# A change to a kernel

A Trainium2 kernel in raw Bass. Each change is traced through the code before it is run; then its result is given, and at the end why.

## The inputs

From the reference program:

~~~python
kernel_name = 'mk_perceiver_d1_seqx_r4_c85bb1'
~~~

The reference program's inputs, by name, type and shape:

~~~text
x: float32 [32, 64, 512]
ctx_2048: float32 [32, 256, 512]
mask_BxSx4224_bf0: bool [32, 64, 1056]
L0_xattn_wq: float32 [512, 512]
L0_xattn_wk: float32 [512, 512]
L0_xattn_wv: float32 [512, 512]
L0_xattn_wo: float32 [512, 512]
L0_attn_W_Q: float32 [16, 512, 128]
L0_attn_b_Q: float32 [16, 128]
L0_attn_W_K: float32 [16, 512, 128]
L0_attn_b_K: float32 [16, 128]
L0_attn_W_V: float32 [16, 512, 128]
L0_attn_b_V: float32 [16, 128]
L0_attn_W_O: float32 [16, 128, 512]
L0_attn_b_O: float32 [512]
L0_ffn_gate_up_packed: int32 [2816, 64]
L0_ffn_gate_up_scales: float16 [4, 2816]
L0_ffn_down_packed: int32 [512, 176]
L0_ffn_down_scales: float16 [11, 512]
~~~

## The kernel

This version passes the check below. Parts that the changes do not touch are left out, as marked.

~~~python
from contextlib import ExitStack
import concourse.bass as bass
from concourse import mybir
F32 = mybir.dt.float32
F16 = mybir.dt.float16
I32 = mybir.dt.int32
ALU = mybir.AluOpType
ACT = mybir.ActivationFunctionType
P = 128
B, S, D = 32, 64, 512
KV = 256
TOK = B * S
TILE = 512
NT = TOK // TILE
TT = TILE // P
KD = D // P
HEADS, DH = 16, 128
HALF = DH // 2
PAIRS = HEADS // 2
FF = 1408
FB = FF // P
LN_EPS = 1e-5
RMS_EPS = 1e-6
LOWEST = -3.0e38
XS = 2.0 ** 8
WS = 2.0 ** 11
AS = 2.0 ** 6
XATTN_SCALE = float(D) ** -0.5
HEAD_SCALE = float(DH) ** -0.5
RSQRT_MAGIC = 0x5F3759DF
class Banks:
    def __init__(self, nc, ctx, name, before, body):
        self.filled = [ctx.enter_context(nc.semaphore(f"{name}_bank{b}_filled")) for b in range(8)]
        self.moved = [ctx.enter_context(nc.semaphore(f"{name}_bank{b}_moved")) for b in range(8)]
        self.ahead, self.uses, self.at = [0] * 8, [0] * 8, {}
        for unit, bank in before:
            self.at["before", unit] = (bank, self.ahead[bank])
            self.ahead[bank] += 1
        for unit, bank in body:
            self.at["body", unit] = (bank, self.uses[bank])
            self.uses[bank] += 1
    def place(self, t, unit):
        if t is None:
            return self.at["before", unit]
        bank, k = self.at["body", unit]
        return bank, t * self.uses[bank] + (self.ahead[bank] + k)
    def bank(self, t, unit):
        return self.place(t, unit)[0]
    def wait_room(self, pe, t, unit):
        bank, earlier = self.place(t, unit)
        if not (isinstance(earlier, int) and earlier == 0):
            pe.wait_ge(self.moved[bank], earlier)
    def wait_filled(self, eng, t, unit):
        bank, earlier = self.place(t, unit)
        eng.wait_ge(self.filled[bank], earlier + 1)
    def wait_moved(self, eng, t, unit):
        bank, earlier = self.place(t, unit)
        eng.wait_ge(self.moved[bank], earlier + 1)
    def before(self, t, unit):
        bank, k = self.at["body", unit]
        behind = self.ahead[bank] + k + 1 - self.uses[bank]
        assert behind >= 0
        return bank, t * self.uses[bank] + behind
    def wait_filled_before(self, eng, t, unit):
        bank, count = self.before(t, unit)
        eng.wait_ge(self.filled[bank], count)
    def wait_moved_before(self, eng, t, unit):
        bank, count = self.before(t, unit)
        eng.wait_ge(self.moved[bank], count)
    def fills(self, ins, t, unit):
        ins.then_inc(self.filled[self.bank(t, unit)], 1)
    def moves(self, ins, t, unit):
        ins.then_inc(self.moved[self.bank(t, unit)], 1)
ROOT_STEPS = 2 + 9
RMS_STEPS = 1 + ROOT_STEPS
def inverse_root(dve, stat, done):
    var, half, y, y2 = stat["var"], stat["half"], stat["y"], stat["y2"]
    done(dve.tensor_scalar(half[:, :], var[:, :].bitcast(I32), 1, None, ALU.logical_shift_right))
    done(dve.tensor_scalar(y[:, :].bitcast(I32), half[:, :], -1, RSQRT_MAGIC, ALU.mult, ALU.add))
    for _ in range(3):
# ... lines 81 to 87 stand in the diff
        dve.wait_ge(step, t * steps + n[0])
        if not isinstance(t, int):
            dve.nop(nofuse=True)
    def done(ins, wait=True):
        ins.then_inc(step, 1)
        n[0] += 1
        if wait:
            all_done()
    if 1 in parts:
        for i in range(blocks):
# ... lines 98 to 118 stand in the diff
        (lh, ll), (rh, rl) = left[i], right[i]
        pe.matmul(out, lh, rh, start=(first and i == 0), stop=False)
        pe.matmul(out, lh, rl, start=False, stop=False)
        last = pe.matmul(out, ll, rh, start=False, stop=(final and i == k - 1))
    return last
def stat_buffers(sb):
    return {"six": sb("ln_six", [P, TT, 6], F32), "meanvar": sb("ln_meanvar", [P, TT, 2], F32),
            "var": sb("ln_var", [P, TT], F32), "half": sb("ln_half", [P, TT], I32),
            "y": sb("ln_y", [P, TT], F32), "y2": sb("ln_y2", [P, TT], F32)}
HALF_TILE = 2 * P
NH = TOK // HALF_TILE
def xattn_phase(nc, psum, ident, x_rows, ctx_kv, ctx_t, wq, wk, wv, wo, own_new, identity, x1_rows, w_hi, w_lo, w_rows, xn, stat,
                head_weights, hqk_hi, hqk_lo, mask_loaded_x1_stored):
    with ExitStack() as ctx:
        def sb(name, shape, dt):
            return ctx.enter_context(nc.sbuf_tensor("xa_" + name, shape, dt))
        def sem(name):
            return ctx.enter_context(nc.semaphore("xa_" + name))
        xt_hi, xt_lo = sb("xt_hi", [P, 2, KD, HALF_TILE], F16), sb("xt_lo", [P, 2, KD, HALF_TILE], F16)
        q_t, k_t = sb("q_t", [P, 2, KD, HALF_TILE], F32), sb("k_t", [P, 2, KD, HALF_TILE], F32)
        v_new = sb("v_new", [P, 2, D], F32)
        kv = sb("kv", [P, 2, 4, D], F32)
# ... lines 141 to 149 left out
        rows_loaded = [sem("rows0_loaded"), sem("rows1_loaded")]
        x_loaded, res_loaded = [sem("x0_loaded"), sem("x1_loaded")], [sem("res0_loaded"), sem("res1_loaded")]
        first_x1_loaded = sem("first_x1_loaded")
        kv_loaded, kv_t_loaded = [sem(f"kv{p}_loaded") for p in range(2)], [sem(f"kv_t{p}_loaded") for p in range(2)]
        w_hi_done, w_lo_done = sem("w_hi_done"), sem("w_lo_done")
        head_hi_done, head_lo_done = sem("head_hi_done"), sem("head_lo_done")
        ln_step, xn_ready, xt_hi_done = sem("ln_step"), sem("xn_ready"), sem("xt_hi_done")
        x1_ln_step, x1_ready = sem("x1_ln_step"), sem("x1_ready")
        low_top_ready, exp_done = sem("low_top_ready"), sem("exp_done")
        inv_ready, att_hi_done = sem("inv_ready"), sem("att_hi_done")
        identity_loaded = sem("identity_loaded")
        x1_stored = [sem("even_x1_stored"), sem("odd_x1_stored")]
        turn_x = [(("x", i), 6 + i) for i in range(2)]
        before = turn_x + [(("q", i), 2 + i) for i in range(2)] + [(("k", i), 6 + i) for i in range(2)] + \
# ... lines 164 to 169 left out
        banks = Banks(nc, ctx, "xa", before, body)
# ... lines 171 to 176 left out
        def psum_of(t, unit, n=512):
            return psum[:, banks.bank(t, unit), 0:n]
        def rows_of(tensor, first, n):
            return tensor[first:first + n, :].rearrange("(b p) d -> p b d", p=P)
        def block_of(i):
            return slice(i * P, (i + 1) * P)
        block = ctx.enter_context(nc.Block())
        @block.sync
        def _(sp):
            def load_x(j):
                sp.dma_start(xn[:, 2 * (j % 2):2 * (j % 2) + 2, :], rows_of(x_rows, j * HALF_TILE, HALF_TILE)).then_inc(x_loaded[j % 2], 16)
            def load_weight(i, w):
                sp.dma_start(w_rows[:, i % 2, :].rearrange("p (b d) -> p b d", d=D), rows_of(w, 0, D)).then_inc(rows_loaded[i % 2], 16)
# ... lines 190 to 216 left out
            for j in range(NH):
                last_tile = j == NH - 1
# ... lines 219 to 256 left out
        def _(pe):
            def turn_xn(j):
                pe.wait_ge(xn_ready, 2 * j + 2)
                for i in range(2):
                    t, unit = turned(j, i)
                    banks.wait_room(pe, t, unit)
                    for k in range(2):
                        for b in range(2):
                            last = pe.transpose(psum[:, banks.bank(t, unit), (2 * k + b) * P:(2 * k + b + 1) * P],
                                                xn[:, 2 * (j % 2) + b, block_of(2 * i + k)], ident[:, :])
                    banks.fills(last, t, unit)
# ... lines 268 to 347 left out
            for j in range(NH):
                last_tile = j == NH - 1
# ... lines 350 to 379 left out
        def _(act):
# ... lines 381 to 391 left out
            def move_qk(j, w, i):
                t, unit = made(j, "qk"[w], i)
                to = (q_t, k_t)[w]
# ... lines 395 to 412 left out
            for j in range(NH):
                last_tile = j == NH - 1
# ... lines 415 to 443 left out
            def normalize(j):
                dve.wait_ge(x_loaded[j % 2], 16 * (j // 2 + 1))
                at = slice(2 * (j % 2), 2 * (j % 2) + 2)
                layernorm(dve, j, xn[:, at, :], xn[:, at, :], stat, ln_step, xn_ready, blocks=2)
# ... lines 448 to 509 left out
                    banks.moves(dve.scalar_tensor_tensor(att_lo[:, p, :, :].rearrange("p a b -> p (a b)"), psum_of(j, ("turn", p)), AS,
                                                         att_hi[:, p, :, :].rearrange("p a b -> p (a b)"), ALU.mult, ALU.subtract),
                                j, ("turn", p))
# ... lines 513 to 533 left out
    def bank(self, unit):
        return self.where[unit][0]
    def earlier(self, runs, unit):
        bank, count = self.where[unit]
# ... lines 538 to 541 left out
    def wait_room(self, pe, runs, unit):
        n = self.earlier(runs, unit)
        if not (isinstance(n, int) and n == 0):
            pe.wait_ge(self.moved[self.bank(unit)], n)
    def wait_filled(self, eng, runs, unit):
        eng.wait_ge(self.filled[self.bank(unit)], self.earlier(runs, unit) + 1)
    def wait_moved(self, eng, runs, unit):
        eng.wait_ge(self.moved[self.bank(unit)], self.earlier(runs, unit) + 1)
    def fills(self, ins, unit):
        ins.then_inc(self.filled[self.bank(unit)], 1)
    def moves(self, ins, unit):
        ins.then_inc(self.moved[self.bank(unit)], 1)
# ... lines 554 to 557 left out
        flat = hqk_lo[:, :, :].rearrange("p a n -> p (a n)")
        at = [0]
# ... lines 560 to 563 left out
        self.x2 = hqk_hi[:, :, :].rearrange("p a n -> p (a n)").bitcast(F32).rearrange("p (b d) -> p b d", d=D)
# ... lines 565 to 586 left out
        last = pe.matmul(out, z_lo[:, i, at], wo_hi[:, head, :], start=False, stop=(head == HEADS - 1))
# ... lines 588 to 591 left out
def heads_phase(nc, psum, ident, x1_rows, xn, stat, head_weights, hqk_hi, hqk_lo, w_rows, b_q, b_k, b_v,
                rope_cos, rope_sin, causal, w_o, wo_hi, wo_lo, z_scratch, first_z, x1_stored, small_loaded_z_stored,
                early, early_sems, b_o, shifts, gu_scales, gu_codes):
    with ExitStack() as ctx:
        def sb(name, shape, dt):
            return ctx.enter_context(nc.sbuf_tensor("hd_" + name, shape, dt))
        def sem(name):
            return ctx.enter_context(nc.semaphore("hd_" + name))
# ... lines 600 to 602 left out
        xt_hi, xt_lo = sb("xt_hi", [P, KD, TILE], F16), sb("xt_lo", [P, KD, TILE], F16)
# ... lines 604 to 619 left out
        ln_step, xn_ready, xt_hi_done = sem("ln_step"), sem("xn_ready"), sem("xt_hi_done")
# ... lines 621 to 624 left out
        banks = Sections(nc, ctx, "hd", {
            "turn": [(("x", k), k) for k in range(KD)],
            "proj": [(("q", 0), 0), (("q", 1), 1), (("k", 0), 2), (("k", 1), 3), (("v", 0), 6), (("v", 1), 7)],
            "att": [("scores", 4), ("probs", 5), (("z", 0), 0), (("z", 1), 1)],
            "last": [("last_scores", 2), ("last_probs", 3), (("last_z", 0), 0), (("last_z", 1), 1)] +
                    [(("merge", i), MERGE_BANKS[0] + i) for i in range(TT)],
        })
        def psum_of(unit):
            return psum[:, banks.bank(unit), :]
# ... lines 634 to 654 left out
            def tile(t, last_tile):
                step(Step(t * PAIRS, t + 1, 0, 1, first_of=None if last_tile else t))
                on_the_side(t, last_tile)
                with eng.Fori(1, PAIRS - 1) as n:
                    step(Step(t * PAIRS + n, t + 1, n, n + 1))
                if not last_tile:
                    step(Step(t * PAIRS + (PAIRS - 1), t + 1, PAIRS - 1, 0, turn_next=True))
# ... lines 662 to 667 left out
        def _(sp):
# ... lines 669 to 699 left out
            def step(s):
# ... lines 701 to 718 left out
        def _(pool):
            def step(s):
# ... lines 721 to 737 left out
        def _(pe):
            def turn_xn(runs, nth):
                if nth is not None:
                    pe.wait_ge(xn_ready, nth * TT)
                for k in range(KD):
                    banks.wait_room(pe, runs, ("x", k))
                    for i in range(TT):
                        last = pe.transpose(psum_of(("x", k))[:, i * P:(i + 1) * P], xn[:, i, k * P:(k + 1) * P], ident[:, :])
                    banks.fills(last, ("x", k))
# ... lines 747 to 750 left out
            def project(s, w, half):
                unit = ("qk"[w], half)
                banks.wait_room(pe, s.runs_proj, unit)
                pair = s.next_pair
# ... lines 755 to 760 left out
            def step(s):
# ... lines 762 to 825 left out
        def _(act):
            def first_halves(runs):
                for k in range(KD):
                    banks.wait_filled(act, runs, ("x", k))
                    act.activation(xt_hi[:, k, :], psum_of(("x", k)), ACT.Copy).then_inc(xt_hi_done, 1)
            first_halves({})
            for k in range(KD):
                if k >= 2:
                    act.wait_ge(loaded[k % 2], 16)
                act.activation(wv_hi[:, k, :], w_rows[:, k % 2, :], ACT.Copy, scale=WS).then_inc(w_hi_done, 1)
            def step(s):
                if s.turn_next:
                    first_halves(s.runs_turn)
                if s.att:
                    act.wait_ge(low_top_ready, s.a + 1)
                    for n in range(SEQS):
                        last = act.activation(probs[:, n, :], probs[:, n, :], ACT.Exp, bias=low_top[:, n:n + 1],
                                              scale=HEAD_SCALE, accum_out=total[:, n:n + 1])
# ... lines 844 to 850 left out
                    for h in range(2):
# ... lines 852 to 855 left out
                        act.activation(z_hi[:, h, :], psum_of((s.z, h)), ACT.Identity,
                                       bias=bias_v[:, bass.ds(s.pair * 2 + h, 1)]).then_inc(z_hi_done, 1)
                if s.proj:
                    for half in range(2):
                        unit = ("v", half)
                        banks.wait_filled(act, s.runs_proj, unit)
                        banks.moves(act.activation(v[:, 2 * half:2 * half + 2, :].rearrange("p i d -> p (i d)"), psum_of(unit), ACT.Copy,
                                                   scale=AS / (XS * WS)), unit)
            act.wait_ge(bias_scaled, 2)
            act.wait_ge(zeros_set, 1)
            def on_the_side(t, last_tile):
                act.wait_ge(loaded[0], t * 16 + 32)
                act.activation(w_rows[:, 0, :], w_rows[:, 0, :], ACT.Copy, scale=WS).then_inc(wo_scaled, 1)
                act.wait_ge(wo_scaled, t + 1)
                act.activation(wo_hi[:, bass.ds(t * 4, 4), :].rearrange("p n m -> p (n m)"), w_rows[:, 0, :],
                               ACT.Copy).then_inc(wo_hi_done, 1)
            for_each_step(nc.scalar, on_the_side, step)
        @block.vector
        def _(dve):
            def second_halves(runs, nth):
                for k in range(KD):
                    dve.wait_ge(xt_hi_done, nth * KD + (k + 1))
                    banks.moves(dve.tensor_tensor(xt_lo[:, k, :], psum_of(("x", k)), xt_hi[:, k, :], ALU.subtract), ("x", k))
            second_halves({}, 0)
            for k in range(KD):
                dve.wait_ge(w_hi_done, k + 1)
                dve.scalar_tensor_tensor(wv_lo[:, k, :], w_rows[:, k % 2, :], WS, wv_hi[:, k, :],
                                         ALU.mult, ALU.subtract).then_inc(w_lo_done, 1)
            dve.wait_ge(small_loaded_z_stored, 16 * HEADS_SMALL)
            dve.tensor_scalar(bias[:, :, :, :].rearrange("p a b q -> p (a b q)"), bias[:, :, :, :].rearrange("p a b q -> p (a b q)"),
                              XS * WS, None, ALU.mult).then_inc(bias_scaled, 1)
            dve.tensor_scalar(bias_v[:, :], bias_v[:, :], AS, None, ALU.mult).then_inc(bias_scaled, 1)
            dve.wait_ge(bias_scaled, 2)
            dve.memset(probs_t[:, :, :, :], 0.0).then_inc(zeros_set, 1)
            def by_sequence(ap):
                return ap.rearrange("p (s n) -> p s n", n=S)
            def table(t):
# ... lines 893 to 899 stand in the diff
                    banks.wait_filled(dve, s.runs_proj, unit)
                    for tab, slot in (first, second):
                        last = dve.scalar_tensor_tensor(by_sequence(products[:, w, slot, :]), by_sequence(psum_of(unit)),
                                                        bias[:, w, half, bass.ds(s.next_pair, 1)], table(tab), ALU.add, ALU.mult)
                    banks.moves(last, unit)
                banks.wait_moved(dve, s.runs_proj, ("qk"[w], 1))
                dve.tensor_tensor(rotated[HALF:P, w, 0, :], products[0:HALF, w, 1, :], products[0:HALF, w, 3, :], ALU.add)
                dve.tensor_tensor(rotated[0:HALF, w, 1, :], products[HALF:P, w, 0, :], products[HALF:P, w, 2, :],
                                  ALU.subtract).then_inc(added_dve, 1)
            def step(s):
                if s.turn_next:
                    second_halves(s.runs_turn, s.turns)
                if s.att:
                    banks.wait_filled(dve, s.runs_scores, s.scores)
                    dve.nop(nofuse=True)
                    for n in range(SEQS):
                        last = dve.tensor_tensor_reduce(probs[:, n, :], psum_of(s.scores)[:, n * S:(n + 1) * S], mask[:, :], 1.0, LOWEST,
                                                        ALU.add, ALU.max, top[:, n:n + 1])
                    banks.moves(last, s.scores)
                    banks.wait_moved(dve, s.runs_scores, s.scores)
                    dve.tensor_scalar(low_top[:, :], top[:, :], -HEAD_SCALE, None, ALU.mult).then_inc(low_top_ready, 1)
# ... lines 921 to 923 left out
                    dve.tensor_tensor(probs[:, :, :], probs[:, :, :], inv_total[:, :].unsqueeze(2).broadcast_to([P, SEQS, S]),
                                      ALU.mult).then_inc(probs_ready, 1)
# ... lines 926 to 939 left out
FS = 2.0 ** 6
HS = 1.0 / FS
FP4_AS_F16 = 2.0 ** 14
GU = 2 * FF
# ... lines 944 to 954 left out
def merge_phase(nc, psum, z_scratch, x1_rows, wo_hi, wo_lo, gu_codes, down_codes, down_scales,
                first_z, z_stored, early, early_sems, xn, stat, gu, gu_scale, down_hi, down_lo):
    with ExitStack() as ctx:
        def sb(name, shape, dt):
            return ctx.enter_context(nc.sbuf_tensor("mg_" + name, shape, dt))
        def sem(name):
            return ctx.enter_context(nc.semaphore("mg_" + name))
        z_pairs, x2 = (first_z, early.second_z), early.x2
# ... lines 963 to 969 left out
        gu_loaded = [sem("gu0_loaded"), sem("gu1_loaded")]
        down_loaded, step, gu_decoded = sem("down_loaded"), sem("step"), sem("gu_decoded")
        hi_done, lo_done, value_ready = sem("hi_done"), sem("lo_done"), sem("value_ready")
        x1_loaded, x1_ready = sem("x1_loaded"), sem("x1_ready")
        z_loaded = [sem("z0_loaded"), sem("z1_loaded")]
        z_used = [sem("z0_used"), sem("z1_used")]
        merged, added, ln_step, xn_ready = sem("merged"), sem("added"), sem("ln_step"), sem("xn_ready")
# ... lines 977 to 980 left out
        jobs = []
# ... lines 982 to 988 left out
        def _(sp):
# ... lines 990 to 1020 left out
        def _(pool):
# ... lines 1022 to 1031 left out
        def _(pe):
# ... lines 1033 to 1048 left out
        def _(act):
            for n, (_, _, _, hi, _) in enumerate(jobs):
                act.wait_ge(value_ready, n + 1)
                act.activation(hi, value[:, n % 2, 0:hi.shape[-1]], ACT.Copy).then_inc(hi_done, 1)
        @block.vector
        def _(dve):
            steps = [0]
            def last(ins):
                steps[0] += 1
                ins.then_inc(step, 1)
                dve.wait_ge(step, steps[0])
# ... lines 1060 to 1078 left out
            def decode(job):
# ... lines 1080 to 1083 left out
                c, bit, scale, hi, lo = jobs[job]
# ... lines 1085 to 1094 left out
                dve.scalar_tensor_tensor(value[:, job % 2, 0:w], as_f16, FP4_AS_F16 * FS, scale, ALU.mult, ALU.mult).then_inc(value_ready, 1)
            def add(t, i):
# ... lines 1097 to 1101 left out
                dve.wait_ge(x1_ready, b + 1)
                dve.scalar_tensor_tensor(x2[:, b, :], psum[:, bank_of(t, i), :], ZW_UNSCALE, x2[:, b, :], ALU.mult, ALU.add).then_inc(added, 1)
            pieces = len(gu_jobs) + len(jobs)
            share = -(-pieces // (NT * TT))
            for b in range(NT * TT):
                for n in range(b * share, min((b + 1) * share, pieces)):
                    if n < len(gu_jobs):
                        decode_gu(n)
                    else:
                        decode(n - len(gu_jobs))
                add(b // TT, b % TT)
# ... lines 1113 to 1119 stand in the diff
        def sem(name):
            return ctx.enter_context(nc.semaphore("ff_" + name))
        UNITS, SLOTS = 2 * FB, 5
        xt_hi, xt_lo = sb("xt_hi", [P, KD, TILE], F16), sb("xt_lo", [P, KD, TILE], F16)
        part = sb("part", [P, SLOTS, 2, TILE], F32)
        gate = sb("gate", [P, 2, TILE], F32)
# ... lines 1126 to 1317 stand in the diff
    z = nc.dram_tensor("z_scratch", (2, HEADS, DH, TOK), F16).ap()
    with ExitStack() as ctx:
        psum = ctx.enter_context(nc.psum_tensor("psum", [P, 8, 512], F32))
        ident = ctx.enter_context(nc.sbuf_tensor("ident", [P, P], F32))
        x1_stored, z_stored = ctx.enter_context(nc.semaphore("x1_stored")), ctx.enter_context(nc.semaphore("z_stored"))
        def sb(name, shape, dt):
            return ctx.enter_context(nc.sbuf_tensor(name, shape, dt))
        wo_hi, wo_lo = sb("wo_hi", [P, HEADS, D], F16), sb("wo_lo", [P, HEADS, D], F16)
        xn, stat = sb("xn", [P, TT, D], F32), stat_buffers(sb)
        w_rows = sb("w_rows", [P, 2, HEADS * DH], F32)
        first_z = tuple(w_rows[:, i, :].bitcast(F16).rearrange("p (h t) -> p h t", t=TILE) for i in range(2))
        hqk_hi, hqk_lo = sb("hqk_hi", [P, 2 * KD, HEADS * DH], F16), sb("hqk_lo", [P, 2 * KD, HEADS * DH], F16)
        early, early_sems = Early(hqk_hi, hqk_lo), EarlySems(nc, ctx)
        xattn_phase(nc, psum, ident, x.rearrange("b s d -> (b s) d"), ctx_2048, ctx_t, wq, wk, wv, wo,
                    own_new, identity, x1, wo_hi, wo_lo, w_rows, xn, stat, head_weights, hqk_hi, hqk_lo, x1_stored)
        heads_phase(nc, psum, ident, x1, xn, stat, head_weights, hqk_hi, hqk_lo, w_rows, b_q, b_k, b_v,
                    rope_cos, rope_sin, causal, w_o, wo_hi, wo_lo, z, first_z, x1_stored, z_stored,
                    early, early_sems, b_o, shifts, gu_scales, gu_codes)
        gu, gu_scale = sb("gu", [P, KD, GU], F16), sb("gu_scale", [P, 2 * FB * KD], F32)
# ... lines 1337 to 1346 stand in the diff
def _constants():
    import numpy as np
    own_new = np.zeros((P, KV + P), np.float32)
    at = np.arange(P)
    own = at[:, None] // S == at[None, :] // S
    own_new[:, KV:] = np.where(own, 0.0, -1.0e30)
    causal = np.where(at[None, :S] <= at[:, None] % S, 0.0, -1.0e30).astype(np.float32)
    inv_freq = (1.0 / np.float32(10000.0) ** (np.arange(0, DH, 2, dtype=np.float32) / np.float32(DH))).astype(np.float32)
    freqs = np.outer(inv_freq, np.arange(S, dtype=np.float32)).astype(np.float32)
    unscale = np.float32(1.0 / (XS * WS))
    rope = {f"rope_{f.__name__}": np.tile(f(freqs).astype(np.float32) * unscale, (2, 1)) for f in (np.cos, np.sin)}
# ... lines 1358 to 1361 left out
    at = np.arange(P)
# ... lines 1363 to 1396 left out
def kernel(**inputs):
# ... lines 1398 to 1403 left out
    for name, a in [(n, _laid_out(n, inputs)) for n in _INS] + list(_constants().items()):
        a = _np.ascontiguousarray(a)
        arrays[f"in_{name}_dram"] = a
        args.append(nc.dram_tensor(f"in_{name}_dram", a.shape, _mybir.dt.from_np(a.dtype), kind="ExternalInput").ap())
# ... lines 1408 to 1411 left out
~~~

## The check

Each version is built for the chip and then run in the instruction-level simulator with its race detector on. The run must end, and the outputs must be finite and agree with the reference within bounds. A version can fail by a data race, a semaphore race, a deadlock, NaN or inf, wrong values, a read of memory that it has not written, or a refusal by the build. The simulator fills memory that was never written with NaN and refuses most reads of bytes that still belong to an earlier tile. The race detector takes semaphore waits and drains, with what follows from them, as order. Queue order serves between TensorE's matmuls and transposes, except in the row-tile case below; on another engine it does not order a compute instruction's write after an earlier compute instruction's read, whatever the distance. It also counts as data races, when nothing orders them, two engines on one PSUM bank and 32-partition quadrant, reads included; two matmuls from different row tiles of one tiling mode into one bank and quadrant; and two Pool instructions in which different Q7 cores both read or both write the same 16 partitions, the cores being counted from each operand's start partition. A wait on an engine's compute instruction covers its earlier compute instructions. Most reads of SBUF or PSUM bytes last written under another tensor's name are refused, padding included.

## Change 1, to the kernel above

~~~diff
--- before.py
+++ after.py
@@ -81,7 +81,7 @@
         done(dve.tensor_tensor(y2[:, :], y[:, :], y[:, :], ALU.mult))
         done(dve.scalar_tensor_tensor(y2[:, :], y2[:, :], -0.5, var[:, :], ALU.mult, ALU.mult))
         done(dve.scalar_tensor_tensor(y[:, :], y2[:, :], 1.5, y[:, :], ALU.add, ALU.mult))
-def layernorm(dve, t, src, dst, stat, step, ready, by_code=False, parts=(1, 2), blocks=TT):
+def layernorm(dve, t, src, dst, stat, step, ready, by_code=False, parts=(1, 2, 3), blocks=TT):
     n = [0]
     steps = 2 * blocks + 1 + ROOT_STEPS + 1
     def all_done():
@@ -98,21 +98,22 @@
             done(dve.bn_stats(stat["six"][:, i, :], src[:, i, :]), wait=(i == blocks - 1))
         for i in range(blocks):
             done(dve.bn_aggr(stat["meanvar"][:, i, :], stat["six"][:, i, :]), wait=(i == blocks - 1))
-    if 2 not in parts:
+    now = {k: v[:, 0:blocks] for k, v in stat.items() if k not in ("six", "meanvar")}
+    y = now["y"]
+    if 2 in parts:
+        n[0] = 2 * blocks
+        done(dve.tensor_scalar(now["var"], stat["meanvar"][:, 0:blocks, 1], LN_EPS, None, ALU.add))
+        inverse_root(dve, now, done)
+        done(dve.tensor_scalar(y, y, XS, None, ALU.mult))
+        assert n[0] == steps
+    if 3 not in parts:
         return
-    n[0] = 2 * blocks
-    now = {k: v[:, 0:blocks] for k, v in stat.items() if k not in ("six", "meanvar")}
-    done(dve.tensor_scalar(now["var"], stat["meanvar"][:, 0:blocks, 1], LN_EPS, None, ALU.add))
-    inverse_root(dve, now, done)
-    y = now["y"]
-    done(dve.tensor_scalar(y, y, XS, None, ALU.mult))
     for i in range(blocks):
         to, from_ = dst[:, i, :], src[:, i, :]
         if by_code:
             to = to.rearrange("p (g j w) -> p g j w", g=KD, j=8)
             from_ = from_.rearrange("p (g w j) -> p g j w", g=KD, j=8)
         dve.tensor_scalar(to, from_, stat["meanvar"][:, i, 0:1], y[:, i:i + 1], ALU.subtract, ALU.mult).then_inc(ready, 1)
-    assert n[0] == steps
 def three_passes(pe, out, left, right, first=True, final=True):
     k = len(left)
     for i in range(k):
@@ -893,7 +894,7 @@
                 return t[:, :].unsqueeze(1).broadcast_to([P, TILE // S, S])
             def on_the_side(t, last_tile):
                 if not last_tile:
-                    layernorm(dve, t, xn, xn, stat, ln_step, xn_ready, parts=(2,))
+                    layernorm(dve, t, xn, xn, stat, ln_step, xn_ready, parts=(2, 3))
             def rotate(s, w):
                 for half, (first, second) in enumerate((((cos, 0), (sin, 1)), ((sin, 2), (cos, 3)))):
                     unit = ("qk"[w], half)
@@ -1113,7 +1114,7 @@
                 if b == TT - 1:
                     dve.wait_ge(added, TT)
                     layernorm(dve, 0, x2[:, 0:TT, :], xn, stat, ln_step, xn_ready, by_code=True)
-def ffn_phase(nc, psum, ident, x2, xn, stat, gu, gu_scale, down_hi, down_lo, h_hi, h_lo, result, out_rows):
+def ffn_phase(nc, psum, ident, x2, xn, stat, gu, gu_scale, down_hi, down_lo, h_pairs, result, junk, out_rows):
     with ExitStack() as ctx:
         def sb(name, shape, dt):
             return ctx.enter_context(nc.sbuf_tensor("ff_" + name, shape, dt))
@@ -1126,192 +1127,242 @@
         hidden = sb("hidden", [P, 2, TILE], F32)
         squares = sb("squares", [P, TT], F32)
         rms = {k: sb("rms_" + k, [P, TT], I32 if k == "half" else F32) for k in ("var", "half", "y", "y2")}
-        ln_step, xn_ready, xt_hi_done, out_stored = sem("ln_step"), sem("xn_ready"), sem("xt_hi_done"), sem("out_stored")
+        ln_step, xn_ready, xt_hi_done = sem("ln_step"), sem("xn_ready"), sem("xt_hi_done")
+        out_stored = [sem("out0_stored"), sem("out1_stored")]
         h_hi_done, h_lo_done = sem("h_hi_done"), sem("h_lo_done")
         squares_done, rms_step = sem("squares_done"), sem("rms_step")
         summed, silu_done, hidden_done = sem("summed"), sem("silu_done"), sem("hidden_done")
-        warm = [(("warm", i), i) for i in range(4)]
-        turn = [(("x", k), 4 + k) for k in range(KD)]
-        hid = [((u, g), (4 + 4 * u + g) % 8) for u in range(UNITS) for g in range(KD)]
-        banks = Banks(nc, ctx, "ff", warm + turn, hid + [(("y", i), i) for i in range(TT - 1)] + turn + [(("y", TT - 1), TT - 1)])
-        def psum_of(t, unit):
-            return psum[:, banks.bank(t, unit), :]
+        early, late = range(FB - 2), range(FB - 2, FB)
+        jobs = [(i, b) for i in (0, 1) for b in early] + [(i, b) for i in (0, 1) for b in late] + [(i, b) for i in (2, 3) for b in range(FB)]
+        pair = len(jobs) // 2
+        def jobs_at(t):
+            if t == NT - 1:
+                return [jobs], None
+            first = pair if t == 0 else len(early)
+            per_unit = [0] * UNITS
+            if first < pair:
+                for n in range(pair - first):
+                    per_unit[n // 2] += 1
+                start = -(-(pair - first) // 2) + 3
+                spaces = [start + n // 2 for n in range(pair)]
+            else:
+                spaces = [3 + n * (UNITS - 4) // pair for n in range(pair)]
+            for u in spaces:
+                per_unit[u] += 1
+            at, split = first, []
+            for n in per_unit:
+                split.append(jobs[at:at + n])
+                at += n
+            assert at == len(jobs)
+            return [jobs[0:first]], split
+        def block_done_before(t, i):
+            _, split = jobs_at(t)
+            if split is None:
+                return None
+            for u in range(UNITS):
+                if (i, FB - 1) in split[u]:
+                    return u
+            return -1
+        ROTATE = 6
+        in_order = [("x", 0, k) for k in range(KD)]
+        for t in range(NT):
+            in_order += [("p", t, u, g) for u in range(UNITS) for g in range(KD)]
+            if t < NT - 1:
+                in_order += [("x", t + 1, k) for k in range(KD)]
+        placed = [(unit, n % ROTATE) for n, unit in enumerate(in_order)]
+        placed += [(("y", t, i), i - 2 if t == NT - 1 and i >= 2 else ROTATE + i % 2) for t in range(NT) for i in range(TT)]
+        banks = Banks(nc, ctx, "ff", placed, [])
+        def psum_of(unit):
+            return psum[:, banks.bank(None, unit), :]
         def block_of(i):
             return slice(i * P, (i + 1) * P)
         def scale_of(u, g):
             at = (u % 2 * FB + u // 2) * KD + g
             return gu_scale[:, at:at + 1]
+        def slot_of(t, u):
+            return (t * UNITS + u) % SLOTS
         block = ctx.enter_context(nc.Block())
         @block.sync
         def _(sp):
-            with nc.sync.Fori(0, NT) as t:
-                for first, n in ((0, TT - 1), (TT - 1, 1)):
-                    banks.wait_moved(sp, t, ("y", first + n - 1))
-                    sp.nop(nofuse=True)
-                    sp.dma_start(out_rows[bass.ds(t * TILE + first * P, n * P), :].rearrange("(b p) d -> p b d", p=P),
-                                 result[:, first:first + n, :]).then_inc(out_stored, 16)
-            sp.wait_ge(out_stored, 32 * NT)
+            for t in range(NT):
+                for p in range(2):
+                    for i in (2 * p, 2 * p + 1):
+                        banks.wait_moved(sp, None, ("y", t, i))
+                    first = t * TILE + 2 * p * P
+                    sp.dma_start(out_rows[first:first + 2 * P, :].rearrange("(b p) d -> p b d", p=P),
+                                 result[:, 2 * p:2 * p + 2, :]).then_inc(out_stored[p], 16)
+            for p in range(2):
+                sp.wait_ge(out_stored[p], 16 * NT)
         @block.gpsimd
         def _(pool):
-            with nc.gpsimd.Fori(0, NT) as t:
+            for t in range(NT):
                 for b in range(FB + 2):
                     for u in (2 * b, 2 * b + 1) if b < FB else ():
                         for g in (2, 3):
-                            banks.wait_moved(pool, t, (u, g))
-                            pool.nop(nofuse=True)
-                        pool.tensor_tensor(part[:, u % SLOTS, 0, :], part[:, u % SLOTS, 0, :], part[:, u % SLOTS, 1, :],
-                                           ALU.add).then_inc(summed, 1)
+                            banks.wait_moved(pool, None, ("p", t, u, g))
+                        slot = slot_of(t, u)
+                        pool.tensor_tensor(part[:, slot, 0, :], part[:, slot, 0, :], part[:, slot, 1, :], ALU.add).then_inc(summed, 1)
                     if b >= 2:
-                        pool.wait_ge(h_hi_done, t * FB + (b - 1))
-                        pool.tensor_tensor(h_lo[:, b - 2, :], hidden[:, b % 2, :], h_hi[:, b - 2, :], ALU.subtract).then_inc(h_lo_done, 1)
+                        n = t * FB + b - 2
+                        pool.wait_ge(h_hi_done, n + 1)
+                        h_hi, h_lo = h_pairs[t % 2]
+                        pool.tensor_tensor(h_lo[:, b - 2, :], hidden[:, n % 2, :], h_hi[:, b - 2, :], ALU.subtract).then_inc(h_lo_done, 1)
         @block.tensor
         def _(pe):
-            def turn_xn(t, nth):
-                if t is not None:
-                    pe.wait_ge(xn_ready, nth * TT)
+            def turn_xn(t):
+                if t:
+                    pe.wait_ge(xn_ready, t * TT)
                 for k in range(KD):
-                    banks.wait_room(pe, t, ("x", k))
+                    unit = ("x", t, k)
+                    banks.wait_room(pe, None, unit)
                     for i in range(TT):
-                        last = pe.transpose(psum_of(t, ("x", k))[:, block_of(i)], xn[:, i, block_of(k)], ident[:, :])
-                    banks.fills(last, t, ("x", k))
-            turn_xn(None, 0)
-            for unit, _ in warm:
-                last = pe.transpose(psum_of(None, unit)[:, 0:P], ident[:, :], ident[:, :])
-                banks.fills(last, None, unit)
-            def tile(t, last_tile):
-                for k in range(KD):
-                    banks.wait_moved_before(pe, t, ("x", k))
-                for u in range(UNITS):
-                    first = u % 2 * FF + u // 2 * P
-                    for g in range(KD):
-                        banks.wait_room(pe, t, (u, g))
-                        pe.matmul(psum_of(t, (u, g)), gu[:, g, first:first + P], xt_hi[:, g, :], start=True, stop=False)
-                        last = pe.matmul(psum_of(t, (u, g)), gu[:, g, first:first + P], xt_lo[:, g, :], start=False, stop=True)
-                        banks.fills(last, t, (u, g))
-                def down(i, blocks):
-                    unit = ("y", i)
-                    if 0 in blocks:
-                        banks.wait_room(pe, t, unit)
-                    for b in blocks:
-                        if i == 0:
-                            pe.wait_ge(h_lo_done, t * FB + (b + 1))
-                        last = three_passes(pe, psum_of(t, unit), [(h_hi[:, b, block_of(i)], h_lo[:, b, block_of(i)])],
-                                            [(down_hi[:, b, :], down_lo[:, b, :])], first=(b == 0), final=(b == FB - 1))
-                    if FB - 1 in blocks:
-                        banks.fills(last, t, unit)
-                for blocks in (range(FB - 2), range(FB - 2, FB)):
-                    down(0, blocks)
-                    down(1, blocks)
-                for i in range(2, TT):
-                    if i == TT - 1 and not last_tile:
-                        turn_xn(t, t + 1)
-                    down(i, range(FB))
-            with nc.tensor.Fori(0, NT - 1) as t:
-                tile(t, False)
-            tile(NT - 1, True)
+                        last = pe.transpose(psum_of(unit)[:, block_of(i)], xn[:, i, block_of(k)], ident[:, :])
+                    banks.fills(last, None, unit)
+            def gate_up(t, u):
+                first = u % 2 * FF + u // 2 * P
+                for g in range(KD):
+                    unit = ("p", t, u, g)
+                    if u == 0:
+                        banks.wait_moved(pe, None, ("x", t, g))
+                    banks.wait_room(pe, None, unit)
+                    pe.matmul(psum_of(unit), gu[:, g, first:first + P], xt_hi[:, g, :], start=True, stop=False)
+                    banks.fills(pe.matmul(psum_of(unit), gu[:, g, first:first + P], xt_lo[:, g, :], start=False, stop=True), None, unit)
+            def down(t, i, b):
+                unit = ("y", t, i)
+                h_hi, h_lo = h_pairs[t % 2]
+                if b == 0:
+                    banks.wait_room(pe, None, unit)
+                if i == 0:
+                    pe.wait_ge(h_lo_done, t * FB + b + 1)
+                last = three_passes(pe, psum_of(unit), [(h_hi[:, b, block_of(i)], h_lo[:, b, block_of(i)])],
+                                    [(down_hi[:, b, :], down_lo[:, b, :])], first=(b == 0), final=(b == FB - 1))
+                if b == FB - 1:
+                    banks.fills(last, None, unit)
+            turn_xn(0)
+            for u in range(UNITS):
+                gate_up(0, u)
+            for t in range(NT):
+                (alone,), beside = jobs_at(t)
+                for i, b in alone:
+                    down(t, i, b)
+                if beside is not None:
+                    turn_xn(t + 1)
+                    for u in range(UNITS):
+                        gate_up(t + 1, u)
+                        for i, b in beside[u]:
+                            down(t, i, b)
         @block.scalar
         def _(act):
             def first_halves(t):
                 for k in range(KD):
-                    banks.wait_filled(act, t, ("x", k))
-                    act.activation(xt_hi[:, k, :], psum_of(t, ("x", k)), ACT.Copy).then_inc(xt_hi_done, 1)
-            first_halves(None)
-            for i, (unit, _) in enumerate(warm):
-                banks.wait_filled(act, None, unit)
-                banks.moves(act.activation(squares[:, i:i + 1], psum_of(None, unit)[:, 0:1], ACT.Copy), None, unit)
-            def tile(t, last_tile):
-                def scale_groups(u):
-                    if u >= SLOTS:
-                        b = (u - SLOTS) // 2
-                        act.wait_ge(hidden_done if u % 2 == 0 else silu_done, t * FB + (b + 1))
-                        act.nop(nofuse=True)
-                    for g in range(2):
-                        banks.wait_filled(act, t, (u, g))
-                        banks.moves(act.activation(part[:, u % SLOTS, g, :], psum_of(t, (u, g)), ACT.Copy, scale=scale_of(u, g)), t, (u, g))
-                def silu(b):
-                    if b >= 2:
-                        act.wait_ge(hidden_done, t * FB + (b - 1))
-                        act.nop(nofuse=True)
-                    act.wait_ge(summed, t * UNITS + (2 * b + 1))
-                    act.activation(gate[:, b % 2, :], part[:, 2 * b % SLOTS, 0, :], ACT.Silu, scale=1.0 / XS).then_inc(silu_done, 1)
+                    banks.wait_filled(act, None, ("x", t, k))
+                    act.activation(xt_hi[:, k, :], psum_of(("x", t, k)), ACT.Copy).then_inc(xt_hi_done, 1)
+            def scale_groups(t, u):
+                m = t * UNITS + u
+                if m >= SLOTS:
+                    act.wait_ge(hidden_done if u % 2 == 0 else silu_done, (m - SLOTS) // 2 + 1)
+                for g in range(2):
+                    unit = ("p", t, u, g)
+                    banks.wait_filled(act, None, unit)
+                    banks.moves(act.activation(part[:, slot_of(t, u), g, :], psum_of(unit), ACT.Copy, scale=scale_of(u, g)), None, unit)
+            def silu(t, b):
+                n = t * FB + b
+                if n >= 2:
+                    act.wait_ge(hidden_done, n - 1)
+                act.wait_ge(summed, t * UNITS + 2 * b + 1)
+                act.activation(gate[:, n % 2, :], part[:, slot_of(t, 2 * b), 0, :], ACT.Silu, scale=1.0 / XS).then_inc(silu_done, 1)
+            def hidden_hi(t, b):
+                n = t * FB + b
+                act.wait_ge(hidden_done, n + 1)
+                act.activation(h_pairs[t % 2][0][:, b, :], hidden[:, n % 2, :], ACT.Copy).then_inc(h_hi_done, 1)
+            def square(t, i):
+                if t:
+                    act.wait_ge(squares_done, (t - 1) * TT + i + 1)
+                banks.wait_filled(act, None, ("y", t, i))
+                act.activation(junk[:, i, :], psum_of(("y", t, i)), ACT.Square, accum_out=squares[:, i:i + 1]).then_inc(squares_done, 1)
+            for t in range(NT):
+                if t:
+                    for i in range(TT):
+                        if block_done_before(t - 1, i) == -1:
+                            square(t - 1, i)
+                first_halves(t)
                 for b in range(FB + 2):
                     if b < FB:
-                        scale_groups(2 * b)
+                        scale_groups(t, 2 * b)
                     if 1 <= b <= FB:
-                        silu(b - 1)
+                        silu(t, b - 1)
                     if b < FB:
-                        scale_groups(2 * b + 1)
+                        scale_groups(t, 2 * b + 1)
                     if b >= 2:
-                        act.wait_ge(hidden_done, t * FB + (b - 1))
-                        act.activation(h_hi[:, b - 2, :], hidden[:, b % 2, :], ACT.Copy).then_inc(h_hi_done, 1)
-                for i in range(TT):
-                    if i == TT - 1 and not last_tile:
-                        first_halves(t)
-                    banks.wait_filled(act, t, ("y", i))
-                    if i >= 2:
-                        act.wait_ge(squares_done, t * TT + (i - 1))
-                    act.activation(gate[:, i % 2, :], psum_of(t, ("y", i)), ACT.Square,
-                                   accum_out=squares[:, i:i + 1]).then_inc(squares_done, 1)
-                act.wait_ge(squares_done, t * TT + TT)
-                act.nop(nofuse=True)
-            with nc.scalar.Fori(0, NT - 1) as t:
-                tile(t, False)
-            tile(NT - 1, True)
+                        hidden_hi(t, b - 2)
+                    if t and b < FB:
+                        for i in range(TT):
+                            if block_done_before(t - 1, i) in range(max(2 * b - 1, 0), 2 * b + 1):
+                                square(t - 1, i)
+            for i in range(TT):
+                square(NT - 1, i)
         @block.vector
         def _(dve):
-            def second_halves(t, nth):
+            def second_halves(t):
                 for k in range(KD):
-                    dve.wait_ge(xt_hi_done, nth * KD + (k + 1))
-                    banks.moves(dve.tensor_tensor(xt_lo[:, k, :], psum_of(t, ("x", k)), xt_hi[:, k, :], ALU.subtract), t, ("x", k))
-            second_halves(None, 0)
-            def tile(t, first_tile, last_tile):
-                def scale_and_add(u):
-                    for g in (2, 3):
-                        banks.wait_filled(dve, t, (u, g))
-                        banks.wait_moved(dve, t, (u, g - 2))
-                        dve.nop(nofuse=True)
-                        to = part[:, u % SLOTS, g - 2, :]
-                        banks.moves(dve.scalar_tensor_tensor(to, psum_of(t, (u, g)), scale_of(u, g), to, ALU.mult, ALU.add), t, (u, g))
-                def gated(b):
-                    dve.wait_ge(summed, t * UNITS + (2 * b + 2))
-                    dve.nop(nofuse=True)
-                    if b >= 2:
-                        dve.wait_ge(h_lo_done, t * FB + (b - 1))
-                        dve.nop(nofuse=True)
-                    dve.wait_ge(silu_done, t * FB + (b + 1))
-                    dve.scalar_tensor_tensor(hidden[:, b % 2, :], part[:, (2 * b + 1) % SLOTS, 0, :], HS / XS, gate[:, b % 2, :],
-                                             ALU.mult, ALU.mult).then_inc(hidden_done, 1)
+                    unit = ("x", t, k)
+                    dve.wait_ge(xt_hi_done, t * KD + k + 1)
+                    banks.moves(dve.tensor_tensor(xt_lo[:, k, :], psum_of(unit), xt_hi[:, k, :], ALU.subtract), None, unit)
+            def scale_and_add(t, u):
+                for g in (2, 3):
+                    unit = ("p", t, u, g)
+                    banks.wait_filled(dve, None, unit)
+                    banks.wait_moved(dve, None, ("p", t, u, g - 2))
+                    to = part[:, slot_of(t, u), g - 2, :]
+                    banks.moves(dve.scalar_tensor_tensor(to, psum_of(unit), scale_of(u, g), to, ALU.mult, ALU.add), None, unit)
+            def gated(t, b):
+                n = t * FB + b
+                dve.wait_ge(summed, t * UNITS + 2 * b + 2)
+                if n >= 2:
+                    dve.wait_ge(h_lo_done, n - 1)
+                dve.wait_ge(silu_done, n + 1)
+                dve.scalar_tensor_tensor(hidden[:, n % 2, :], part[:, slot_of(t, 2 * b + 1), 0, :], HS / XS, gate[:, n % 2, :],
+                                         ALU.mult, ALU.mult).then_inc(hidden_done, 1)
+            def normalize(t, parts):
+                if 1 in parts:
+                    for k in range(KD):
+                        banks.wait_filled(dve, None, ("x", t - 1, k))
+                layernorm(dve, t - 1, x2[:, t * TT:(t + 1) * TT, :], xn, stat, ln_step, xn_ready, by_code=True, parts=parts)
+            def finish(t, p):
+                at = slice(2 * p, 2 * p + 2)
+                dve.wait_ge(squares_done, t * TT + 2 * p + 2)
+                n = [(2 * t + p) * RMS_STEPS]
+                def done(ins):
+                    ins.then_inc(rms_step, 1)
+                    n[0] += 1
+                    dve.wait_ge(rms_step, n[0])
+                done(dve.tensor_scalar(rms["var"][:, at], squares[:, at], 1.0 / D, RMS_EPS, ALU.mult, ALU.add))
+                inverse_root(dve, {k: v[:, at] for k, v in rms.items()}, done)
+                if t:
+                    dve.wait_ge(out_stored[p], 16 * t)
+                for i in (2 * p, 2 * p + 1):
+                    unit = ("y", t, i)
+                    banks.moves(dve.scalar_tensor_tensor(result[:, i, :], psum_of(unit), rms["y"][:, i:i + 1], x2[:, t * TT + i, :],
+                                                         ALU.mult, ALU.add), None, unit)
+            for t in range(NT):
+                if t and block_done_before(t - 1, 1) == -1:
+                    finish(t - 1, 0)
+                second_halves(t)
                 for b in range(FB + 1):
-                    if b < FB:
-                        scale_and_add(2 * b)
-                        scale_and_add(2 * b + 1)
+                    for u in (2 * b, 2 * b + 1) if b < FB else ():
+                        scale_and_add(t, u)
+                        if t:
+                            for p in range(2):
+                                if u % 2 == 0 and block_done_before(t - 1, 2 * p + 1) in range(max(u - 1, 0), u + 1):
+                                    finish(t - 1, p)
                     if b:
-                        gated(b - 1)
-                if not last_tile:
-                    layernorm(dve, t, x2[:, bass.ds(t * TT + TT, TT), :], xn, stat, ln_step, xn_ready, by_code=True)
-                    second_halves(t, t + 1)
-                for part_, blocks in enumerate((range(TT - 1), range(TT - 1, TT))):
-                    at = slice(blocks.start, blocks.stop)
-                    dve.wait_ge(squares_done, t * TT + blocks.stop)
-                    dve.nop(nofuse=True)
-                    n = [part_ * RMS_STEPS]
-                    def done(ins):
-                        ins.then_inc(rms_step, 1)
-                        n[0] += 1
-                        dve.wait_ge(rms_step, t * (2 * RMS_STEPS) + n[0])
-                    done(dve.tensor_scalar(rms["var"][:, at], squares[:, at], 1.0 / D, RMS_EPS, ALU.mult, ALU.add))
-                    inverse_root(dve, {k: v[:, at] for k, v in rms.items()}, done)
-                    if part_ == 0 and not first_tile:
-                        dve.wait_ge(out_stored, t * 32)
-                        dve.nop(nofuse=True)
-                    for i in blocks:
-                        banks.moves(dve.scalar_tensor_tensor(result[:, i, :], psum_of(t, ("y", i)), rms["y"][:, i:i + 1],
-                                                             x2[:, bass.ds(t * TT + i, 1), :].rearrange("p a d -> p (a d)"),
-                                                             ALU.mult, ALU.add), t, ("y", i))
-            tile(0, True, False)
-            with nc.vector.Fori(1, NT - 1) as t:
-                tile(t, False, False)
-            tile(NT - 1, False, True)
+                        gated(t, b - 1)
+                    if 0 < t < NT - 1 and b in (1, 2, 3):
+                        normalize(t + 1, (b,))
+                if t == 0:
+                    normalize(1, (1, 2, 3))
+            for p in range(2):
+                finish(NT - 1, p)
 def whole_kernel(nc, x, ctx_2048, ctx_t, wq, wk, wv, wo, head_weights, b_q, b_k, b_v, w_o, b_o, gu_codes, gu_scales, down_codes,
                  down_scales, identity, own_new, causal, rope_cos, rope_sin, shifts, out):
     x1 = nc.dram_tensor("x1_scratch", (TOK, D), F32).ap()
@@ -1337,10 +1388,12 @@
         down_hi, down_lo = sb("down_hi", [P, FB, D], F16), sb("down_lo", [P, FB, D], F16)
         merge_phase(nc, psum, z, x1, wo_hi, wo_lo, gu_codes, down_codes, down_scales,
                     first_z, z_stored, early, early_sems, xn, stat, gu, gu_scale, down_hi, down_lo)
+        def halves_in(*tensors):
+            return tuple(a[:, 0:FB * TILE].rearrange("p (b t) -> p b t", t=TILE) for a in tensors)
         flat = hqk_lo[:, :, :].rearrange("p a n -> p (a n)")
-        h_hi, h_lo = (flat[:, i * FB * TILE:(i + 1) * FB * TILE].rearrange("p (b t) -> p b t", t=TILE) for i in range(2))
-        result = w_rows[:, 0, :].rearrange("p (b d) -> p b d", d=D)
-        ffn_phase(nc, psum, ident, early.x2, xn, stat, gu, gu_scale, down_hi, down_lo, h_hi, h_lo, result, out.rearrange("b s d -> (b s) d"))
+        h_pairs = (halves_in(flat, flat[:, FB * TILE:]), halves_in(*(w[:, :, :].rearrange("p a n -> p (a n)") for w in (wo_hi, wo_lo))))
+        result, junk = (w_rows[:, i, :].rearrange("p (b d) -> p b d", d=D) for i in range(2))
+        ffn_phase(nc, psum, ident, early.x2, xn, stat, gu, gu_scale, down_hi, down_lo, h_pairs, result, junk, out.rearrange("b s d -> (b s) d"))
 _INS = ["x", "ctx_2048", "ctx_t", "L0_xattn_wq", "L0_xattn_wk", "L0_xattn_wv", "L0_xattn_wo",
         "head_weights", "L0_attn_b_Q", "L0_attn_b_K", "L0_attn_b_V", "L0_attn_W_O", "L0_attn_b_O",
         "L0_ffn_gate_up_packed", "L0_ffn_gate_up_scales", "L0_ffn_down_packed", "L0_ffn_down_scales"]
~~~

### Trace

1. Hunks in order.
 - `layernorm`: default parts become (1, 2, 3). Statistics, root and apply are split; the assert moves into part 2.
 - heads `on_the_side`: (2,) becomes (2, 3).
 - `ffn_phase` signature: `h_pairs`, `result`, `junk`.
 - `ffn_phase` body: `Fori` loops unrolled over t=0..3; the warm transposes and the nops go; `out_stored` becomes two semaphores; the down product of tile t is interleaved with gate/up of t+1; gate/up and turns rotate over banks 0-5 with y in 6-7; slots and `hidden`/`gate` are indexed globally; squares go to `junk`; `finish` works on pairs of blocks.
 - `whole_kernel`: the second h pair lies in `wo_hi`/`wo_lo`, `junk` in `w_rows[:, 1]`.

2. `layernorm` counts. With blocks=4, steps = 8+1+11+1 = 21. Part 1 gives 8 increments. Part 2 sets `n[0] = 2 * blocks` and adds 1+11+1, so the assert holds at 21. Part (1,) alone meets `if 3 not in parts: return`, as it formerly met the test on 2. Heads (2, 3) is the old (2,). With blocks=2 steps is 17, and 4+13 agrees.

3. Job lists. FB=11, UNITS=22, `early` has 9 blocks, `jobs` 18+4+22=44, `pair`=22.
 - t=0: first=22; spaces `3 + n*18//22` run 3..20; 22+22=44.
 - t=1,2: first=9; 13 jobs go two per unit to units 0..6; start=7+3=10; 22 jobs at units 10..20; 9+13+22=44.
 - t=3: all alone.
 - `block_done_before`: t=0 gives -1, -1, 11, 20; t=1,2 gives 5, 6, 15, 20.
 - ACT tests {2b-1, 2b}: squares fall at b=6 and 10 for t=0 (two before the tile), and at b=3, 3, 8, 10 for t=1,2. DVE finishes at u=6 and u=20, or before the tile for t=0 p=0. Every block is met once, in the order i=0..3, so `squares_done` counts match.

4. Bank counts. `in_order` has 4×92=368 units, bank n%6. Can the two movers of one bank meet a wait out of order? Unit n+6 has g shifted by 2, so ACT and DVE alternate on `moved[bank]`. The PE's `wait_room` needs unit n moved before filling n+6, and the mover of n+6 first waits on `filled`, in x units through ACT's `xt_hi_done`. Each increment is therefore ordered after the last, and no semaphore race follows. Units 366 and 367 are p(3,21,2) and p(3,21,3) in banks 0 and 1, followed by y(3,2) and y(3,3), whose waits cover them.

5. PSUM groups. y(t,0) and y(t,1) are open together, but in banks 6 and 7; gate/up `start=True` clears only banks 0-5. By the Trainium skill's PSUM page the clear covers one bank, so no partial sum is lost. Two readers of a y bank: ACT squares it, and DVE reads after `squares_done >= t*TT + 2*p + 2`. In x units DVE follows `xt_hi_done`. No collision is left.

6. Does interleaving close a cycle? Tile 2, DVE at u=6: `finish(1, 0)` needs squares_done 6, from ACT at the end of b=3.
 - ACT first needs p(2,7,0) and p(2,7,1), whose rooms come from p(2,5,2) and p(2,5,3), already moved by DVE.
 - silu(2) needs the sum of unit 4; hidden_hi(1) needs gated(1), done at DVE b=2.
 - PE before gate_up(7) needs beside[6] = (1,10), with h_lo of tile 1, which depends on no tile-2 product.
 So ACT arrives and DVE proceeds. At u=20 the same holds: p(21,0) needs p(19,2); silu(9) needs unit 18; hidden_hi(8) needs gated(8) from b=9.

7. PE room for y. Tile 0: (2,0) at u=3 needs y(0,0) moved by `finish(0, 0)` at the start of DVE tile 1, after two squares that ACT does before `first_halves(1)`. Those follow the alone jobs, and the turn of x1 needs only `xn_ready` 4, given at the end of DVE tile 0. Tiles 1,2: (2,0) at u=10 and (3,0) at u=15 follow the finish at u=6. y(1,0) needs y(0,2), moved at u=20 of tile 1, before the tile-1 downs need anything else. No cycle.

8. `part` slots. m=t*22+u keeps u's parity. For even m the old holder m-5 is odd: `hidden_done >= (m-5)//2+1` covers gated's read, and gated waited on `summed`, covering Pool. For odd m `silu_done` covers the read, with Pool before it. Example m=51: 24, silu n=23, block 1 of tile 2, already issued in ACT's b=2. Closed.

9. `hidden`, `gate`. gated(n) waits `h_lo_done >= n-1`, so Pool's read of n-2 and, through `h_hi_done`, ACT's are finished. silu(n) waits `hidden_done >= n-1`, so gate of n-2 has been read. These hold across tile boundaries because n is global.

10. `h_pairs`. Tile t reuses the pair of t-2. The last down of t-2 sits at gate_up(t-1, 20) in PE order; the write hidden_hi(t,0) follows p(t,·) being filled, later on the PE. The TensorE page states that MATMULs complete in program order. Reads: i=0 waits `h_lo_done`, and every (i,b) with i>0 comes after (0,b). Each half is 11×512=5632 elements; `wo_hi` holds 8192, and `hqk_lo` 16384 takes two. Bytes keep their tensor names and are written before being read.

11. `xn`, `stat`. Is the old part-3 read of `meanvar` and `y` on DVE ordered before the next tile's write? normalize part 1 waits for x(t-1,k) filled; those transposes waited on `xn_ready` at t*4, signalled by the part-3 instructions. That also covers PE's reads of `xn`. normalize(2) in tile 1 waits x(1,·), already needed by second_halves(1). `finish` between parts uses `rms`, not `stat`. turn_xn(2) needs 8 and gets 4+4.

12. `xt_hi`/`xt_lo`. Their new writes follow x(t+1,k) filled, after all gate_up(t) in PE order. DVE's read of `xt_hi` precedes the x move on which PE waits at u==0.

13. `squares`, `rms`, `junk`, `result`. Does square(t,i) overtake finish(t-1,·)? y(1,0) needs y(0,2) moved, inside `finish(0, 1)` after its reads. For t=3, i=2 the room is p(3,21,2), moved by DVE after `finish(2, 1)` at u=20. `rms["y"]` reads end in y moves: finish(3,1) follows y(3,0) and y(3,1), whose rooms are y(2,2) and y(2,3). `rms_step` starts at (2t+p)·12, and each finish makes 1+11. `junk` rewrites wait `(t-1)*TT+i+1`. `result` waits `out_stored[p] >= 16*t`, with one store in flight per semaphore.

14. Legality and space. Each `finish` operation has one PSUM input; Pool touches only SBUF; DVE's SBUF pairs start at partition 0. `junk` is 4×512 F32 within the 2048 of `w_rows[:, 1]`. The SBUF tensors printed do not grow. The removed nops followed waits on loop values; the waits are now constants. The dropped warm copies into `squares` leave no unwritten column, since finish reads only the two already squared. How a `Block` ends is not shown; the merge phase's reads of `wo_hi` and `w_rows` need not rest on it: they are the PE's, and the new writes follow later fills, as the earlier reuse of `w_rows[:, 0]` did.

15. The counts, the interleaving and the write-after-read chains all close. The riskiest access is the write of `squares[:, 2]` for tile 3, whose y bank is no longer 6; moved p(3,21,2), issued on DVE after `finish(2, 1)`, closes it. The forecast is a pass, the remaining doubt being the many cross-engine chains.

Verdict before the run: it passes the check (chance of passing: 90 in 100).

### Result

The version passed the check.

## Why change 1 passed

A near version failed with a data race:

~~~text
RaceCondition: Single-core race (core 0)
READ(ff_rms_var) without proper synchronization with prior op WRITE(ff_rms_var) which is DVE instruction #1869, but this READ is only synchronized with DVE instructions through #1866.
Prior Instruction I-10141 : DVE TensorScalarPtr wait:S[ff_squares_done]>=2 out=[dt.float32@ff_rms_var_set:[[4, 128], [1, 2]]] in=[dt.float32@ff_squares_set:[[4, 128], [1, 2]], 0.001953125, 0.000001] op0=AluOpType.mult reverse0=False op1=AluOpType.add reverse1=False apply_transpose=False is_tensor_scalar_addr=False is_scalar_tensor_tensor=False is_tensor_tensor_scan=False negate_second_output=False  update:S[ff_rms_step]++1
[cut]
~~~

From that version to this one:

~~~diff
--- before.py
+++ after.py
@@ -1298,5 +1298,5 @@
                     if t and b < FB:
                         for i in range(TT):
-                            if block_done_before(t - 1, i) in (2 * b - 1, 2 * b):
+                            if block_done_before(t - 1, i) in range(max(2 * b - 1, 0), 2 * b + 1):
                                 square(t - 1, i)
             for i in range(TT):
@@ -1354,5 +1354,5 @@
                         if t:
                             for p in range(2):
-                                if block_done_before(t - 1, 2 * p + 1) in (u - 1, u) and (u % 2 == 0):
+                                if u % 2 == 0 and block_done_before(t - 1, 2 * p + 1) in range(max(u - 1, 0), u + 1):
                                     finish(t - 1, p)
                     if b:
~~~

The easiest place to break was the `-1` that `block_done_before` returns for a block finished before the next tile's gate/up. For t=0, blocks 0 and 1 give -1, and the code handles them ahead of the tile (`== -1`). The loop tests must then miss them, and `range(max(2 * b - 1, 0), 2 * b + 1)` and `range(max(u - 1, 0), u + 1)` hold only 0 at b=0 and u=0.

The near version tested `(2 * b - 1, 2 * b)` and `(u - 1, u)`, which are (-1, 0) at the first trip. `finish(0, 0)` therefore ran twice, and the squares of blocks 0 and 1 were issued twice. Both runs of `finish` start from `n = [(2 * t + p) * RMS_STEPS]` = 0. The first brings `rms_step` to 12, so the second's waits for 1 to 12 are already met and order nothing. The message fits: the prior write of `ff_rms_var` waits `ff_squares_done>=2` and covers two columns, as `finish(0, 0)` does. The unnamed read is likely the shift in `inverse_root`.

The rule comes from the message and code: on DVE a read needs a wait or an explicit drain that covers its own write. The VectorE page points the same way: it says that AWS's compiler treats a same-engine read after a write as needing a semaphore. The two runs show this for the simulator only.

On a chip. No chip run of this version is shown, and a pass in the simulator leaves that open.

The trace in hindsight. Step 3 decided it, listing the -1 cases and counting each block once, but it misquoted the guard.

Step 1: "y in 6-7" leaves out y(3,2) and y(3,3), which lie in banks 0 and 1, as step 4 has it.

Step 3: "ACT tests {2b-1, 2b}" is false at b=0: the code tests {0}. The stated set {-1, 0} would square blocks 0 and 1 twice, as the near version did. Also "two per unit to units 0..6": 13 jobs put one in unit 6.

Step 4: "so ACT and DVE alternate" is false around turns: x k=0 and 1 and the p(·,0,2), p(·,0,3) six places on are all moved by DVE.

Step 7: "needs only `xn_ready` 4" is false: `turn_xn` also waits for room in each bank, from the last units of tile 0.

Step 11: the transposes of x(t-1,k) waited on `xn_ready` at (t-1)*4, not t*4, and `turn_xn(0)` has no such wait.

Step 14: "Each `finish` operation has one PSUM input": the root operations have none.

The pass settles, for the simulator, the cross-engine chains. The `Block` end in step 14 rested on code that is not shown.

To carry over. When a helper returns -1 for "already done", evaluate each membership test at the first loop trip, where index minus one is also -1, and check that a step-counted routine cannot run twice from the same base count.
